# A change to a kernel

A Trainium2 kernel in raw Bass. Each change is traced through the code before it is run; then its result is given, and at the end why.

## The inputs

From the reference program:

~~~python
kernel_name = 'mk_perceiver_d1_seqx_r4_20a85d'
~~~

The reference program's inputs, by name, type and shape:

~~~text
x: float32 [8, 64, 256]
ctx_768: float32 [8, 1601, 192]
mask_BxS2_bk0: bool [8, 1601]
L0_xattn_ln_x_g: float32 [192]
L0_xattn_ln_x_b: float32 [192]
L0_xattn_ln_l_g: float32 [256]
L0_xattn_ln_l_b: float32 [256]
L0_xattn_qn_g: float32 [64]
L0_xattn_kn_g: float32 [64]
L0_xattn_Wq: float32 [256, 256]
L0_xattn_Wkv: float32 [512, 192]
L0_xattn_Wlkv: float32 [512, 256]
L0_xattn_Wo: float32 [256, 256]
L0_xattn_bo: float32 [256]
L0_attn_mu0: float32 [256]
L0_attn_W_x0: float32 [160, 256]
L0_attn_W_x2: float32 [256, 160]
L0_attn_x_bias: float32 [5, 256]
L0_attn_W_r: float32 [128, 256]
L0_attn_W_w1: float32 [64, 256]
L0_attn_W_w2: float32 [128, 64]
L0_attn_b_w2: float32 [128]
L0_attn_W_k: float32 [128, 256]
L0_attn_W_v: float32 [256, 256]
L0_attn_W_g: float32 [256, 256]
L0_attn_bonus: float32 [4, 32]
L0_attn_gn_weight: float32 [256]
L0_attn_gn_bias: float32 [256]
L0_attn_W_o: float32 [256, 256]
L0_ffn_gate_w: float32 [16, 256]
L0_ffn_e_bias: float32 [16]
L0_ffn_gate_proj: float32 [16, 128, 256]
L0_ffn_up_proj: float32 [16, 128, 256]
L0_ffn_down_proj: float32 [16, 256, 128]
L0_ffn_shared_gate_w: float32 [128, 256]
L0_ffn_shared_up_w: float32 [128, 256]
L0_ffn_shared_down_w: float32 [256, 128]
~~~

## The kernel

This version passes the check below. Parts that the changes do not touch are left out, as marked.

~~~python
from contextlib import ExitStack
import numpy as np
import concourse.bass as bass
from concourse import mybir
F32 = mybir.dt.float32
F32R = mybir.dt.float32r
BF16 = mybir.dt.bfloat16
U8 = mybir.dt.uint8
I32 = mybir.dt.int32
ALU = mybir.AluOpType
ACT = mybir.ActivationFunctionType
AX = mybir.AxisListType
P = 128
B, T, D = 8, 64, 256
S, DC = 1601, 192
H, DH = 4, 64
NT = B * T // P
HALF = DC // 2
W = HALF + 1
ROW = DC + 1
MROW = 1680
MPIECE = B * MROW // P
FULL = S // P
TAIL = S - FULL * P
NG = (FULL + 1) // 2 + 1
NPAIR = H // 2
ROWS = W + 1
NE, INTER, TOPK, TOPG, NGRP = 16, 128, 4, 2, 4
LEVELS = 6
LN_EPS = 1e-5
# ... lines 31 to 54 left out
def build(nc, a, out):
    x_dram = a["x"].rearrange("b t d -> (b t) d").rearrange("(i p) d -> p i d", p=P)
    out_dram = out.rearrange("b t d -> (b t) d").rearrange("(i p) d -> p i d", p=P)
    with ExitStack() as ctx:
        def sb(name, shape, dt=F32):
            return ctx.enter_context(nc.sbuf_tensor(name, shape, dt))
        def sem(name):
            return ctx.enter_context(nc.semaphore(name))
        bank = ctx.enter_context(nc.psum_tensor("bank", [P, 8, 512], F32))
        ps = [bank[:, i, :] for i in range(8)]
        y_bank, misc = ps[6], ps[7]
# ... lines 66 to 91 left out
        before = sb("before", [P, NE * NE])
        gbefore = sb("gbefore", [P, 16])
        neg_half = sb("neg_half", [P, 64])
        ones = sb("ones", [P, P])
# ... lines 96 to 121 left out
        X = sb("X", [P, NT, D])
        big = sb("big", [P, NT, D])
# ... lines 124 to 137 left out
        xh = [xh0, xh1, xh2, xh3]
        *sn, at = carve(at, *[(P, FULL + 2, D)] * 2)
        vlat, qb, part_max, at = carve(at, (P, NT, D), (P, B * NPAIR, P), (P, 2, D))
        xn, wkv_raw, wq, wlkv, qk, _ = carve(at_temp, (P, NT, D), (HALF, 2, 2 * D), (P, 2, D), (P, 2, 2 * D), (P, 2, NT, D))
        klT = big[:].rearrange("p i d -> p (i d)").rearrange("p (a k) -> p a k", a=NPAIR)
        wkT = sb("wkT", [P, NPAIR, 194])
        cst = sb("cst", [P, 2, 2, 6])
        cmv = sb("cmv", [P, 2, FULL + 1, 2])
        cve = sb("cve", [P, 2, FULL + 1])
        crs = sb("crs", [P, 2, FULL + 1])
        csd = sb("csd", [P, FULL + 1])
        cguard = sb("cguard", [P, 2, FULL + 1])
# ... lines 150 to 157 left out
        ysb, olat, yT, diag, mbc, row_max_part, _ = carve(0, (P, NPAIR, ROW), (P, NPAIR, P), (W, 2, NPAIR, P), (P, NPAIR, P), (P, D), (P, D), of=side)
        wt, xpb, fe, _ = carve(0, (65, B * T), (32, B * T), (P, 12, NT, NE), of=side)
# ... lines 160 to 164 left out
        aT, sgb, _ = carve(at_mixed, (P, NT, H, P), (P, NT, D))
        sil0, sil1, inter0, inter1, at_pw = carve(at_mixed, *[(P, B * T)] * 4)
        sil, inter = [sil0, sil1], [inter0, inter1]
        pw, _ = carve(at_pw, (P, 2, NT * NE * NE))
        pw = [pw[:, k].rearrange("p (i a b) -> p i a b", i=NT, a=NE) for k in range(2)]
        *tmix, at = carve(at_tmix, *[(P, B * T)] * 2)
        on, _ = carve(at_tmix - 2 * 2 * B * T, (P, NT, D))
        rblk1, _ = carve(at_tmix, (P, NT, H, P // 2))
        xpa, rT, rkT, ew, vn, sg, ex, ruk, rblk0, at = carve(
            at, (P, B * T), (P, B * T), (P, B * T), (P, NT, 128), (P, NT, D), (P, NT, D), (P, LEVELS, B * T), (P, B * T), (P, NT, H, P // 2))
        rblk = [rblk0, rblk1]
        acc = ex[:, 0:2, :].rearrange("p a (i d) -> p (a i) d", d=D)
        dcoef = sb("dcoef", [P, NT, 4])
        hs = sb("hs", [P, 4, NT * H])
# ... lines 179 to 185 stand in the diff
        tok_T = sem("tok_T"); tok_T_evac = sem("tok_T_evac")
        wkv_scaled = sem("wkv_scaled"); wkv_sums = sem("wkv_sums"); wkv_ready = sem("wkv_ready"); keyq_const = sem("keyq_const"); qkg_ready = sem("qkg_ready"); wk_split = sem("wk_split")
        wkT_mm = sem("wkT_mm"); wkT_evac = sem("wkT_evac")
        lat_mm = sem("lat_mm"); vlat_mm = sem("vlat_mm"); vlat_evac = sem("vlat_evac")
        lat_sq = sem("lat_sq"); lat_ss = sem("lat_ss"); lat_r = sem("lat_r"); lat_n = sem("lat_n")
        lat_nT = sem("lat_nT"); lat_nT_evac = sem("lat_nT_evac"); lat_kT_evac = sem("lat_kT_evac")
        fold_mm = sem("fold_mm"); fold_high = sem("fold_high"); fold_low = sem("fold_low")
        refold_mm = sem("refold_mm"); refold_high = sem("refold_high"); refold_low = sem("refold_low")
        cstat = sem("cstat"); caggr = sem("caggr"); ctx_ready = sem("ctx_ready")
        sdT_mm = sem("sdT_mm"); sdT_evac = sem("sdT_evac")
        xs_split = sem("xs_split"); xs_rest = sem("xs_rest")
        k_mm = sem("k_mm"); k_sq = sem("k_sq"); k_ss = sem("k_ss"); k_r = sem("k_r"); s_norm = sem("s_norm"); s_max = sem("s_max")
# ... lines 198 to 204 stand in the diff
        wx2_zero = sem("wx2_zero"); wx2_in = sem("wx2_in"); mu_mm = sem("mu_mm"); mu_use = sem("mu_use"); mixed_even = sem("mixed_even"); mixed_odd = sem("mixed_odd")
        r_mm = sem("r_mm"); r_evac = sem("r_evac"); kk_mm = sem("kk_mm"); kk_evac = sem("kk_evac")
        w1_mm = sem("w1_mm"); w1_act = sem("w1_act"); w2_mm = sem("w2_mm"); w2_act = sem("w2_act")
        v_mm = sem("v_mm"); v_evac = sem("v_evac"); g_mm = sem("g_mm"); g_act = sem("g_act")
        e_mm = sem("e_mm"); e_act = sem("e_act"); ruk_ready = sem("ruk_ready"); dc_mm = sem("dc_mm")
        left_ready = sem("left_ready"); right_ready = sem("right_ready"); r_zero = sem("r_zero"); a_first = sem("a_first"); a_last = sem("a_last"); v_centred = sem("v_centred"); a_mm = sem("a_mm"); a_pick = sem("a_pick")
        av_mm = sem("av_mm"); vec = sem("vec"); o_gain = sem("o_gain"); o_sq = sem("o_sq")
# ... lines 212 to 215 left out
        gu_mm = sem("gu_mm"); silu = sem("silu"); inter_ready = sem("inter_ready"); down_mm = sem("down_mm"); acc_done = sem("acc_done")
        pool_tick = sem("pool_tick"); vec_tick = sem("vec_tick")
        def rows(t):
            return P if t < FULL else TAIL
        def tiles(g):
            return [2 * g, 2 * g + 1] if 2 * g + 1 < FULL else [2 * g]
        def shape(n):
# ... lines 223 to 236 stand in the diff
        def normed(n):
            return sum(hi - lo for lo, hi in NORMS[:n + 1])
        def kn_sq(i):
# ... lines 240 to 249 stand in the diff
                sp.dma_start(ctxT[b % 2][0:HALF, :, 0:S], a["p_ctxT"][b].rearrange("(c p) s -> p c s", p=HALF)).then_inc(ctxT_in[b % 2], 16)
                if b == 0:
                    sp.wait_ge(mask_ready, 1)
                sp.dma_start(ctxT[b % 2][W:W + 1, 1, :].rearrange("o (p m) -> o p m", m=MPIECE),
                             mask_flat[b * P // B:(b + 1) * P // B, :]).then_inc(ctxT_in[b % 2], 16)
            def spread_sd(b):
                sp.wait_ge(sdT_evac, b + 1)
                sp.dma_start(ctxT[b % 2][HALF:W, 1, 0:(FULL + 1) * P].rearrange("o (t p) -> o t p", p=P), sdT[:]).then_inc(sd_in[b % 2], 16)
            for dst, src in ((ident[:], a["c_ident"]), (cols[:], a["v_cols"]), (lnx[:], a["v_lnx"])):
                sp.dma_start(dst, src).then_inc(setup_in, 16)
# ... lines 260 to 283 stand in the diff
                        (bo[:], a["L0_xattn_bo"].rearrange("(o d) -> o d", o=1)),
                        (sums[:], a["c_sums"]), (pick[:], a["c_pick"]), (headsel[:], a["c_head"]),
                        (wx0[:], a["t_W_x0"].rearrange("(c p) n -> p c n", p=P)),
# ... lines 287 to 321 left out
        def _(pool):
            tick = [0]
            def then(ins):
                tick[0] += 1
                ins.then_inc(pool_tick, 1)
                pool.wait_ge(pool_tick, tick[0])
# ... lines 328 to 331 left out
            then(pool.memset(cmv[:].rearrange("p a t k -> p (a t k)"), 1.0))
            for i in (0, 1):
                then(pool.memset(xh[i][:, :, DC:DC + 1], 1.0))
            pool.memset(qb[:], 0.0).then_inc(pool_const, 1)
            pool.wait_ge(pool_const, 1)
            def rstd(n):
                lo, hi = NORMS[n]
# ... lines 339 to 353 stand in the diff
            def latent_rms(half):
                pool.wait_ge(lat_ss, 4 * (half + 1))
                of_half = lambda v: v[:].rearrange("p (j x) -> p j x", j=2)[:, :, 2 * H * half:2 * H * (half + 1)]
                then(pool.tensor_scalar(of_half(qkr), of_half(qkss), 1.0 / DH, 1e-16, ALU.mult, ALU.max))
                pool.tensor_tensor(of_half(qkr), of_half(qkr), neg_half[:, 0:4 * H].rearrange("p (j x) -> p j x", j=2), ALU.pow).then_inc(lat_r, 1)
            def split_rest(n):
                b, g = divmod(n, NG)
                pool.wait_ge(xs_split, n + 1)
                k = 256 if g < NG - 1 else TAIL
                pool.tensor_tensor(xs_low[n % 3][:, :, 0:k], ctxT[b % 2][:, :, 256 * g:256 * g + k], xs_high[n % 3][:, :, 0:k].bitcast(F32), ALU.subtract).then_inc(xs_rest, 1)
            def key_scales(n):
                pool.wait_ge(k_ss, n + 1)
                r, k = shape(n)
                pool.tensor_tensor(kr[0:r, n % 2, 0:k], kg_[0:r, n % 2, 0:k], neg_half[0:r, 0:4 * k].rearrange("p (t h) -> p t h", h=H), ALU.pow).then_inc(k_r, 1)
            mask_bias()
# ... lines 369 to 375 stand in the diff
            for u in range(groups):
# ... lines 377 to 383 stand in the diff
                    pool.wait_ge(lat_nT, 4)
# ... lines 385 to 392 stand in the diff
            pool.wait_ge(o_evac, 2 * B)
            pool.wait_ge(ln_rstd, 4)
            then(pool.memset(wt[64:65, :], 1.0))
# ... lines 396 to 432 left out
            for h in range(2):
                pool.wait_ge(gn_var, h + 1)
                part = slice(2 * H * h, 2 * H * (h + 1))
# ... lines 436 to 445 left out
        def _(pe):
            def mm(out_, l, r, start=True, stop=True, shared=False):
                return nc.tensor.matmul(out_, l, r, start=start, stop=stop, skip_group_check=shared)
# ... lines 449 to 479 left out
            def turn_queries():
                pe.wait_ge(lat_n, 2)
                for j in range(2):
                    for pair in range(NPAIR):
                        for i in range(NT):
                            last = nc.tensor.transpose(ps[LATENT_BANK[2 * j + pair]][:, i * P:(i + 1) * P], qk[:, j, i, pair * P:(pair + 1) * P], ident[:])
                        last.then_inc(lat_nT, 1)
            def turn_key_weights():
                pe.wait_ge(wkv_ready, 3)
                for pair in range(NPAIR):
                    for c in range(2):
                        last = nc.tensor.transpose(ps[4][:, pair * 194 + c * HALF:pair * 194 + c * HALF + HEIGHT[c]],
# ... lines 492 to 500 stand in the diff
                pe.wait_ge(wkT_evac, 1)
                pe.wait_ge(lat_nT_evac, 1)
                pe.wait_ge(sdT_evac, 1)
                for pair in range(NPAIR):
# ... lines 505 to 511 stand in the diff
                last.then_inc(refold_mm, 1)
            def keys(n):
                b, g = divmod(n, NG)
# ... lines 515 to 519 left out
                    pe.wait_ge(vlat_evac, 2)
                if g == 0 and b >= 4:
# ... lines 522 to 527 stand in the diff
                        for c in range(2):
                            d = DEPTH[c]
                            last = mm(bank[0:rows(t), key_banks(n) + i, :], x_[n % 3][0:d, c, i * P:i * P + rows(t)],
                                      keyq[0:d, c, w_, 0:slot + 1:slot, :], s == 0 and c == 0, s == 2 and c == 1)
                last.then_inc(k_mm, 1)
# ... lines 533 to 555 stand in the diff
            def spread_max(b):
                pe.wait_ge(max_diag, b + 1)
                mm(misc[:, 0:D], ones[:], diag[:].rearrange("p j k -> p (j k)")).then_inc(mbc_mm, 1)
            def context_sum(m):
                b, g = divmod(m, NG)
                pe.wait_ge(exp_done, m + 1)
                if g == 0 and b:
                    pe.wait_ge(y_evac, b)
# ... lines 564 to 574 stand in the diff
                if b + 1 < B:
                    pe.wait_ge(mbc_evac, b + 2)
# ... lines 577 to 587 stand in the diff
                last.then_inc(yT_mm, 1)
            def head_out(b):
                pe.wait_ge(yT_evac, 2 * (b + 1))
                for pair in range(NPAIR):
                    to = misc[:, pair * P:(pair + 1) * P]
                    v = slice(D + pair * P, D + (pair + 1) * P)
                    mm(to, wkv[0:HALF, 0, v], yT[0:HALF, 0, pair, :], True, False)
                    mm(to, wkv[0:W, 1, v], yT[0:W, 1, pair, :], False, False)
                    last = mm(to, olat[:, pair, :], ident[:], False, True)
                last.then_inc(o_mm, 1)
            def project(i, to):
# ... lines 599 to 605 stand in the diff
                if i % 2:
                    last.then_inc(res_mm, 1)
            def turn_tokens(k, to):
                pe.wait_ge(ln_out, normed(2 + k))
                for i in (2 * (k % 2), 2 * (k % 2) + 1):
                    for c in range(2):
                        last = nc.tensor.transpose(to[:, c * 2 * P + (i % 2) * P:c * 2 * P + (i % 2 + 1) * P], big[:, i, c * P:(c + 1) * P], ident[:])
                last.then_inc(tok_T, 1)
            def first_rates(half):
                part = slice(half * 2 * P, (half + 1) * 2 * P)
# ... lines 616 to 628 left out
            turn_sd(0)
            turn_queries()
            fold_queries()
            for u in range(steps):
# ... lines 633 to 666 stand in the diff
                i = ORDER[k]
                for c in range(2):
# ... lines 669 to 671 left out
                    if i < 4:
                        mm(ps[s % 4][:], wx2a[:, i, c * P:(c + 1) * P], xpa[:]).then_inc(mu_mm, 1)
# ... lines 674 to 809 left out
        def _(act):
            A = nc.scalar.activation
# ... lines 812 to 822 left out
            def evac_queries():
                act.wait_ge(qkg_ready, 1)
                for pair in range(NPAIR):
                    act.wait_ge(lat_nT, pair + 1)
                    for h in range(2):
                        part = slice(h * DH, (h + 1) * DH)
# ... lines 829 to 832 left out
            def fold_high_part(j):
                pair, c = divmod(j, 2)
                act.wait_ge(fold_mm, j + 1)
                A(keyq[0:HEIGHT[c], c, 0, 1:5, pair * P:(pair + 1) * P], ps[FOLD_BANK[j]][0:HEIGHT[c], :].rearrange("p (b q) -> p b q", b=4), ACT.Copy).then_inc(fold_high, 1)
            def refold_high_part(b):
                act.wait_ge(refold_mm, b - 3)
                for c in range(2):
                    last = A(keyq[0:HEIGHT[c], c, 0, b % 4 + 1, :], misc[0:HEIGHT[c], 2 * c * P:2 * (c + 1) * P], ACT.Copy)
                last.then_inc(refold_high, 1)
            def evac_sd(b):
                act.wait_ge(sdT_mm, b + 1)
                if b:
                    act.wait_ge(sd_in[(b - 1) % 2], 16 * ((b - 1) // 2 + 1))
                A(sdT[:], (misc if b else ps[5])[0:FULL + 1, 0:P], ACT.Copy).then_inc(sdT_evac, 1)
            def split_high(n):
                b, g = divmod(n, NG)
                if g == 0:
                    act.wait_ge(ctxT_in[b % 2], 32 * (b // 2 + 1))
                    act.wait_ge(sd_in[b % 2], 16 * (b // 2 + 1))
# ... lines 852 to 854 left out
                k = 256 if g < NG - 1 else TAIL
                A(xs_high[n % 3][:, :, 0:k], ctxT[b % 2][:, :, 256 * g:256 * g + k], ACT.Copy).then_inc(xs_split, 1)
# ... lines 857 to 863 stand in the diff
                act.wait_ge(k_mm, n + 1)
                if n >= 2:
                    act.wait_ge(k_ss, n - 1)
                r, k = shape(n)
                A(ksq[n % 2][0:r, 0:k, :], bank[0:r, key_banks(n):key_banks(n) + k, 0:D], ACT.Square).then_inc(k_sq, 1)
            def exponentials(m):
                b, g = divmod(m, NG)
                act.wait_ge(shifted, m + 1)
                v = sn[b % 2]
                if g < NG - 1:
# ... lines 874 to 880 stand in the diff
                    act.wait_ge(shifted, NG * b)
# ... lines 882 to 891 stand in the diff
                    A(yT[0:HEIGHT[c], c, :, :], misc[0:HEIGHT[c], 2 * c * P:2 * (c + 1) * P].rearrange("p (j q) -> p j q", j=NPAIR), ACT.Copy).then_inc(yT_evac, 1)
            def evac_heads(b):
                act.wait_ge(o_mm, b + 1)
                for h in range(2):
                    part = slice(h * DH, (h + 1) * DH)
                    A(oT[part, :, b * T:(b + 1) * T], misc[part, 0:2 * P].rearrange("p (j k) -> p j k", j=NPAIR)[:, :, h * T:(h + 1) * T], ACT.Copy).then_inc(o_evac, 1)
            def evac_tokens(k, bank):
                act.wait_ge(tok_T, 2 + k)
                A(xT[:, :, (k % 2) * 2 * P:(k % 2 + 1) * 2 * P], bank[:].rearrange("p (c k) -> p c k", c=2), ACT.Copy).then_inc(tok_T_evac, 1)
            def first_tanh(half):
                part = slice(half * 2 * P, (half + 1) * 2 * P)
# ... lines 903 to 909 left out
            A(wkT[:, :, 0:2 * HALF + 1], ps[4][:, 0:388].rearrange("p (j k) -> p j k", j=NPAIR)[:, :, 0:2 * HALF + 1], ACT.Copy).then_inc(wkT_evac, 1)
            evac_values(0)
            evac_values(1)
            evac_sd(0)
            evac_queries()
            split_high(0)
            for j in range(4):
# ... lines 917 to 946 stand in the diff
            act.wait_ge(r_mm, 1)
            A(rT[:], ps[4][:], ACT.Copy).then_inc(r_evac, 1)
            act.wait_ge(w2_mm, 1)
            A(ew[:], ps[7][:], ACT.Exp).then_inc(w2_act, 1)
            act.wait_ge(kk_mm, 1)
            A(rkT[:], ps[6][:], ACT.Copy).then_inc(kk_evac, 1)
# ... lines 953 to 981 left out
            for half in range(2):
                evac_tokens(2 + half, ps[half])
                part = slice(half * 2 * P, (half + 1) * 2 * P)
# ... lines 985 to 1001 left out
        def _(dve):
            V = nc.vector
            tick = [0]
            def then(ins):
                tick[0] += 1
                ins.then_inc(vec_tick, 1)
                dve.wait_ge(vec_tick, tick[0])
            def norm_stats(n, src):
                lo, hi = NORMS[n]
# ... lines 1011 to 1016 left out
            def norm_apply(n, src, dst):
                dve.wait_ge(ln_rstd, n + 1)
                for i in range(*NORMS[n]):
                    V.tensor_scalar(dst[:, i, :], src[:, i, :], mv[:, i, 0:1], rs[:, i:i + 1], ALU.subtract, ALU.mult).then_inc(ln_out, 1)
            def norm_tokens(n, src, dst):
                norm_stats(n, src)
                norm_apply(n, src, dst)
# ... lines 1024 to 1039 stand in the diff
                sq = kn_sq(i).rearrange("p (j h d) -> p j h d", j=2, h=H)
                for j in range(2):
                    V.tensor_reduce(qkss[:, (j * NT + i) * H:(j * NT + i + 1) * H], sq[:, j], AX.X, ALU.add).then_inc(lat_ss, 1)
# ... lines 1043 to 1056 left out
            def fold_low_part(j):
                pair, c = divmod(j, 2)
                dve.wait_ge(fold_high, j + 1)
                part = slice(pair * P, (pair + 1) * P)
                V.tensor_tensor(keyq[0:HEIGHT[c], c, 1, 1:5, part], ps[FOLD_BANK[j]][0:HEIGHT[c], :].rearrange("p (b q) -> p b q", b=4),
                                keyq[0:HEIGHT[c], c, 0, 1:5, part].bitcast(F32), ALU.subtract).then_inc(fold_low, 1)
            def refold_low_part(b):
                dve.wait_ge(refold_high, b - 3)
                for c in range(2):
                    last = V.tensor_tensor(keyq[0:HEIGHT[c], c, 1, b % 4 + 1, :], misc[0:HEIGHT[c], 2 * c * P:2 * (c + 1) * P],
                                           keyq[0:HEIGHT[c], c, 0, b % 4 + 1, :].bitcast(F32), ALU.subtract)
                last.then_inc(refold_low, 1)
            def key_sums(n):
                dve.wait_ge(k_sq, n + 1)
                if n >= 2:
                    dve.wait_ge(k_r, n - 1)
                r, k = shape(n)
# ... lines 1074 to 1087 stand in the diff
                                kr[0:r, n % 2, 0:k].unsqueeze(3).broadcast_to([r, k, H, T]), ALU.mult).then_inc(s_norm, 1)
            def running_max(n):
                b, g = divmod(n, NG)
                v = sn[b % 2]
# ... lines 1092 to 1094 left out
                if g > 1:
                    dve.wait_ge(s_max, NG * b + g - 1)
                if g == 1:
                    V.tensor_tensor(part_max[:], v[:, 0:2, :], v[:, 2:4, :], ALU.max).then_inc(s_max, 1)
                elif g < NG - 1:
                    V.tensor_tensor(part_max[:], part_max[:], v[:, 2 * g:2 * g + 2, :], ALU.max).then_inc(s_max, 1)
# ... lines 1101 to 1107 stand in the diff
                    V.tensor_tensor(row_max_part[:], part_max[:, 0, :], part_max[:, 1, :], ALU.max).then_inc(max_ready, 1)
            def max_diagonal(b):
                dve.wait_ge(maxT_mm, b + 1)
                then(V.tensor_reduce(qmax[:], misc[:, 0:D].rearrange("p (j k) -> p j k", j=NPAIR), AX.X, ALU.max))
                V.tensor_tensor(diag[:], ident[:].unsqueeze(1).broadcast_to([P, NPAIR, P]), qmax[:].unsqueeze(2).broadcast_to([P, NPAIR, P]), ALU.mult).then_inc(max_diag, 1)
            def shift_scores(m):
                b, g = divmod(m, NG)
                if g == 0:
                    dve.wait_ge(mbc_evac, b + 1)
                v = sn[b % 2]
                if g < NG - 1:
# ... lines 1119 to 1125 stand in the diff
                then(V.tensor_reduce(lsum[:], y[:, :, DC:ROW + 1], AX.X, ALU.add))
                then(V.reciprocal(rl[:], lsum[:]))
# ... lines 1128 to 1133 stand in the diff
                V.tensor_tensor(olat[:], misc[:, 0:2 * P].rearrange("p (j d) -> p j d", j=NPAIR), rl[:].unsqueeze(2).broadcast_to([P, NPAIR, P]), ALU.mult).then_inc(olat_evac, 1)
            def residual_stats(half, from_):
                tl = slice(2 * half, 2 * half + 2)
                dve.wait_ge(res_mm, half + 1)
                V.tensor_tensor(X[:, tl, :], X[:, tl, :], from_.rearrange("p (i d) -> p i d", i=2), ALU.add).then_inc(res_add, 1)
                dve.wait_ge(res_add, half + 1)
                norm_stats(2 + half, X)
            def differences(half):
                dve.wait_ge(tok_T_evac, 3 + half)
                part = slice(half * 2 * P, (half + 1) * 2 * P)
# ... lines 1144 to 1181 left out
            for n in range(2, NG):
                group_stats(n)
            for i in range(NT):
                latent_sums(i)
            scale_latents(0)
            scale_latents(1)
# ... lines 1188 to 1218 stand in the diff
                for c in range(2):
                    s = 2 * k + c
# ... lines 1221 to 1223 left out
                    V.scalar_tensor_tensor(tmix[c][:], ps[s % 4][:], xbias[:, c, i:i + 1], delta[:, c, :], ALU.add, ALU.mult).then_inc(mu_use, 1)
# ... lines 1225 to 1231 left out
            def right_side(lv):
# ... lines 1233 to 1236 left out
                for h in range(H):
                    part = slice(32 * h, 32 * h + 32)
# ... lines 1239 to 1260 left out
            def gate(half):
                part = slice(2 * H * half, 2 * H * (half + 1))
# ... lines 1263 to 1298 left out
            for half in range(2):
                dve.wait_ge(x_high, half + 1)
                part = slice(half * 2 * P, (half + 1) * 2 * P)
# ... lines 1302 to 1407 left out
~~~

## The check

Each version is built for the chip and then run in the instruction-level simulator with its race detector on. The run must end, and the outputs must be finite and agree with the reference within bounds. A version can fail by a data race, a semaphore race, a deadlock, NaN or inf, wrong values, a read of memory that it has not written, or a refusal by the build. The simulator fills memory that was never written with NaN and refuses most reads of bytes that still belong to an earlier tile.

## Change 1, to the kernel above

~~~diff
--- before.py
+++ after.py
@@ -179,7 +179,7 @@
         fg = sb("fg", [P, 8, NT, NGRP])
         gw = sb("gw", [P, 3, NT, 16])
         x_in = sem("x_in"); lat_in = sem("lat_in"); setup_in = sem("setup_in"); mixer_in = sem("mixer_in"); expert_in = sem("expert_in")
-        ctx_in = [sem(f"ctx_in{i}") for i in range(4)]; ctxT_in = [sem(f"ctxT_in{i}") for i in range(2)]; sd_in = [sem(f"sd_in{i}") for i in range(2)]
+        ctx_in = [[sem(f"ctx_in{i}_{k}") for k in range(2)] for i in range(4)]; ctxT_in = [sem(f"ctxT_in{i}") for i in range(2)]; sd_in = [sem(f"sd_in{i}") for i in range(2)]
         mask_in_sem = sem("mask_in_sem"); stored = sem("stored")
         pool_const = sem("pool_const"); mask_ready = sem("mask_ready")
         ln_stats = sem("ln_stats"); ln_aggr = sem("ln_aggr"); ln_rstd = sem("ln_rstd"); ln_out = sem("ln_out")
@@ -198,7 +198,7 @@
         ls_mm = sem("ls_mm"); ls_evac = sem("ls_evac")
         max_ready = sem("max_ready"); maxT_mm = sem("maxT_mm"); max_diag = sem("max_diag"); mbc_mm = sem("mbc_mm"); mbc_evac = sem("mbc_evac")
         shifted = sem("shifted"); exp_done = sem("exp_done")
-        y_mm = sem("y_mm"); y_evac = sem("y_evac"); olat_mm = sem("olat_mm"); olat_evac = sem("olat_evac")
+        y_part = sem("y_part"); y_mm = sem("y_mm"); y_evac = sem("y_evac"); olat_mm = sem("olat_mm"); olat_evac = sem("olat_evac")
         yT_mm = sem("yT_mm"); yT_evac = sem("yT_evac"); o_mm = sem("o_mm"); o_evac = sem("o_evac")
         res_mm = sem("res_mm"); res_add = sem("res_add")
         d_ready = sem("d_ready"); xx_ready = sem("xx_ready"); xp_mm = sem("xp_mm"); xp_act = sem("xp_act")
@@ -223,14 +223,19 @@
             g = n % NG
             return rows(2 * g), len(tiles(g))
         groups = B * NG
-        SHIFT = NG + 1
-        SUM = NG + 2
-        steps = groups + NG + 4
+        LEAD = NG + 5
+        SHIFT = NG + 2
+        SUM = NG + 3
+        steps = groups + 2 * NG
         def lat_rows(b):
             return slice(T * (b % 2), T * (b % 2) + T)
+        def lat_tile(b):
+            return sn[(b // 2) % 2][lat_rows(b), FULL + 1, :]
         def key_banks(n):
             return (2, 4, 0)[n % 3]
         FOLD_BANK = (4, 5, 2, 3)
+        def spare_bank(b):
+            return ps[key_banks(b * NG - 1) + 1] if b else misc
         block = ctx.enter_context(nc.Block())
         ORDER = [1, 0, 2, 3, 4]
         NORMS = [(0, NT), (0, NT), (0, 2), (2, 4), (0, 2), (2, 4)]
@@ -240,10 +245,12 @@
             return sn[1][:, 2 * i:2 * i + 2, :].rearrange("p a d -> p (a d)")
         @block.sync
         def _(sp):
-            def load_context(b, lo=0, hi=FULL, tail=True):
+            def load_context(b, part):
                 full = a["ctx_768"][b, 0:FULL * P, :].rearrange("(p t) d -> p t d", t=FULL)
-                sp.dma_start(xh[b % 4][:, lo:hi, 0:DC], full[:, lo:hi, :]).then_inc(ctx_in[b % 4], 16)
-                sp.dma_start(xh[b % 4][0:TAIL, FULL, 0:DC], a["ctx_768"][b, FULL * P:S, :]).then_inc(ctx_in[b % 4], 16)
+                lo, hi = ((0, 6), (6, FULL))[part]
+                sp.dma_start(xh[b % 4][:, lo:hi, 0:DC], full[:, lo:hi, :]).then_inc(ctx_in[b % 4][part], 16)
+                if part:
+                    sp.dma_start(xh[b % 4][0:TAIL, FULL, 0:DC], a["ctx_768"][b, FULL * P:S, :]).then_inc(ctx_in[b % 4][1], 16)
             def load_turned(b):
                 if b >= 2:
                     sp.wait_ge(xs_rest, NG * (b - 1))
@@ -260,24 +267,30 @@
             sp.dma_start(X[:], x_dram).then_inc(x_in, 16)
             sp.dma_start(wkv_raw[:], a["t_Wkv"].rearrange("(c p) n -> p c n", p=HALF)).then_inc(setup_in, 16)
             sp.dma_start(mask_in[:], a["p_mask"]).then_inc(mask_in_sem, 16)
-            load_context(0)
+            load_context(0, 0)
+            load_context(0, 1)
             sp.dma_start(wq[:], a["t_Wq"].rearrange("(c p) n -> p c n", p=P)).then_inc(lat_in, 16)
             sp.dma_start(wlkv[:], a["t_Wlkv"].rearrange("(c p) n -> p c n", p=P)).then_inc(lat_in, 16)
             sp.wait_ge(pool_const, 1)
             load_turned(0)
-            load_context(1)
+            load_context(1, 0)
+            load_context(1, 1)
             spread_sd(0)
             for b in range(B):
+                if b + 2 < B:
+                    if b + 2 >= 4:
+                        sp.wait_ge(y_part, NG * (b - 2) + 3)
+                    else:
+                        sp.wait_ge(fold_mm, 4)
+                        sp.wait_ge(lat_nT, 4)
+                        sp.wait_ge(vlat_mm, 2)
+                    load_context(b + 2, 0)
                 if b + 1 < B:
                     load_turned(b + 1)
                 if b + 2 < B:
                     if b + 2 >= 4:
-                        sp.wait_ge(y_mm, b - 1)
-                    else:
-                        sp.wait_ge(fold_mm, 4)
-                        sp.wait_ge(lat_nT, 4)
-                        sp.wait_ge(vlat_mm, 2)
-                    load_context(b + 2)
+                        sp.wait_ge(y_part, NG * (b - 1))
+                    load_context(b + 2, 1)
                 if b == 0:
                     for dst, src in (
                         (wo[:], a["t_Wo"].rearrange("(c p) n -> p c n", p=P)),
@@ -339,15 +352,17 @@
                 pool.wait_ge(ln_aggr, n + 1)
                 then(pool.tensor_scalar(rs[:, lo:hi], mv[:, lo:hi, 1], LN_EPS, None, ALU.add))
                 pool.tensor_tensor(rs[:, lo:hi], rs[:, lo:hi], neg_half[:, 0:hi - lo], ALU.pow).then_inc(ln_rstd, 1)
-            def context_scales(b):
-                pool.wait_ge(caggr, b + 1)
+            def context_scales(b, part):
+                pool.wait_ge(caggr, 2 * b + part + 1)
                 k = b % 2
-                then(pool.tensor_scalar(cve[:, k], cmv[:, k, :, 1], LN_EPS, None, ALU.add))
-                then(pool.tensor_tensor(crs[:, k], cve[:, k], neg_half[:, 0:FULL + 1], ALU.pow))
-                then(pool.tensor_scalar(cguard[:, k], cve[:, k], 1e-16, None, ALU.mult))
-                if b:
+                of = slice(0, 6) if part == 0 else slice(6, FULL + 1)
+                n = of.stop - of.start
+                then(pool.tensor_scalar(cve[:, k, of], cmv[:, k, of, 1], LN_EPS, None, ALU.add))
+                then(pool.tensor_tensor(crs[:, k, of], cve[:, k, of], neg_half[:, 0:n], ALU.pow))
+                then(pool.tensor_scalar(cguard[:, k, of], cve[:, k, of], 1e-16, None, ALU.mult))
+                if b and part == 0:
                     pool.wait_ge(sdT_mm, b)
-                pool.tensor_tensor(csd[:], cve[:, k], crs[:, k], ALU.mult).then_inc(ctx_ready, 1)
+                pool.tensor_tensor(csd[:, of], cve[:, k, of], crs[:, k, of], ALU.mult).then_inc(ctx_ready, 1)
             def mask_bias():
                 pool.wait_ge(mask_in_sem, 16)
                 pool.tensor_scalar(mask_flat[:], mask_in[:], 1.0, -MASKED, ALU.subtract, ALU.mult).then_inc(mask_ready, 1)
@@ -369,7 +384,8 @@
             rstd(0)
             rstd(1)
             then(pool.memset(wx2a[:], 0.0))
-            context_scales(0)
+            context_scales(0, 0)
+            context_scales(0, 1)
             latent_rms(0)
             latent_rms(1)
             split_rest(0)
@@ -377,7 +393,11 @@
                 b, g = divmod(u, NG)
                 if u + 1 < groups:
                     split_rest(u + 1)
+                if g == 2 and b + 1 < B:
+                    context_scales(b + 1, 1)
                 key_scales(u)
+                if g == 0 and b + 1 < B:
+                    context_scales(b + 1, 0)
                 if u == 0:
                     pool.wait_ge(fold_mm, 4)
                     pool.wait_ge(vlat_mm, 2)
@@ -385,8 +405,6 @@
                     for i in (2, 3):
                         last = pool.memset(xh[i][:, :, DC:DC + 1], 1.0)
                     last.then_inc(wx2_zero, 1)
-                if g == 4 and b + 1 < B:
-                    context_scales(b + 1)
                 if u == 6 * NG + 1:
                     rstd(2)
             rstd(3)
@@ -492,9 +510,13 @@
                                                    wkv[0:HEIGHT[c], c, pair * P:(pair + 1) * P], ident[0:HEIGHT[c], 0:HEIGHT[c]])
                 last.then_inc(wkT_mm, 1)
             def turn_sd(b):
-                pe.wait_ge(ctx_ready, b + 1)
-                if b:
-                    pe.wait_ge(ls_evac, b)
+                pe.wait_ge(ctx_ready, 2 * (b + 1))
+                if b == 1:
+                    pe.wait_ge(ls_evac, 1)
+                elif b == 2:
+                    pe.wait_ge(mbc_evac, 1)
+                elif b:
+                    pe.wait_ge(olat_evac, b - 2)
                 to = misc if b else ps[5]
                 nc.tensor.transpose(to[0:FULL + 1, 0:P], csd[:], ident[:]).then_inc(sdT_mm, 1)
             def fold_queries():
@@ -505,7 +527,10 @@
                     for c in range(2):
                         mm(ps[FOLD_BANK[2 * pair + c]][0:HEIGHT[c], :], wkT[:, pair, c * HALF:c * HALF + HEIGHT[c]], qb[:, pair:pair + 4 * NPAIR:NPAIR, :]).then_inc(fold_mm, 1)
             def refold_queries(b):
-                pe.wait_ge(sdT_evac, b - 1)
+                if b == 4:
+                    pe.wait_ge(sdT_evac, 3)
+                else:
+                    pe.wait_ge(o_evac, 2 * (b - 4))
                 for c in range(2):
                     for pair in range(NPAIR):
                         last = mm(misc[0:HEIGHT[c], (2 * c + pair) * P:(2 * c + pair + 1) * P], wkT[:, pair, c * HALF:c * HALF + HEIGHT[c]], qb[:, b * NPAIR + pair, :])
@@ -522,6 +547,8 @@
                     pe.wait_ge(refold_low, b - 3)
                 if n >= 3:
                     pe.wait_ge(s_norm, n - 2)
+                if g == 2 and b:
+                    pe.wait_ge(ls_evac, b + 1)
                 slot = b % 4 + 1
                 for i, t in enumerate(tiles(g)):
                     for s, (x_, w_) in enumerate(((xs_high, 0), (xs_low, 0), (xs_high, 1))):
@@ -533,23 +560,21 @@
             def latent_scores(b):
                 if b == 0:
                     pe.wait_ge(lat_kT_evac, 1)
-                elif b == 1:
-                    pe.wait_ge(mbc_evac, 1)
-                else:
-                    pe.wait_ge(o_evac, 2 * (b - 1))
                 for pair in range(NPAIR):
-                    last = mm(misc[lat_rows(b), pair * P:(pair + 1) * P], klT[:, pair, b * T:(b + 1) * T], qb[:, b * NPAIR + pair, :])
+                    last = mm(spare_bank(b)[lat_rows(b), pair * P:(pair + 1) * P], klT[:, pair, b * T:(b + 1) * T], qb[:, b * NPAIR + pair, :])
                 last.then_inc(ls_mm, 1)
             def turn_max(b):
                 pe.wait_ge(max_ready, b + 1)
-                if 1 <= b <= 4:
+                if b == 0:
+                    pe.wait_ge(sdT_evac, 2)
+                elif b <= 4:
                     pe.wait_ge(refold_low, b)
                 elif b == 5:
                     pe.wait_ge(res_add, 1)
-                elif b == B - 1:
+                elif b == 6:
                     pe.wait_ge(tok_T_evac, 3)
                 else:
-                    pe.wait_ge(sdT_evac, b + 2)
+                    pe.wait_ge(o_evac, 12)
                 for pair in range(NPAIR):
                     last = nc.tensor.transpose(misc[:, pair * P:(pair + 1) * P], row_max_part[:, pair * P:(pair + 1) * P], ident[:])
                 last.then_inc(maxT_mm, 1)
@@ -564,11 +589,12 @@
                 for t in tiles(g):
                     r = rows(t)
                     for pair in range(NPAIR):
-                        mm(y_bank[:, pair * D:pair * D + ROW], sn[b % 2][0:r, t, pair * P:(pair + 1) * P], xh[b % 4][0:r, t, :],
+                        last = mm(y_bank[:, pair * D:pair * D + ROW], sn[b % 2][0:r, t, pair * P:(pair + 1) * P], xh[b % 4][0:r, t, :],
                            t == 0 and pair == 0, False, shared=True)
+                last.then_inc(y_part, 1)
                 if g == NG - 1:
                     for pair in range(NPAIR):
-                        last = mm(y_bank[:, pair * D + ROW:pair * D + ROW + 1], sn[b % 2][lat_rows(b), FULL + 1, pair * P:(pair + 1) * P], ones[lat_rows(b), 0:1],
+                        last = mm(y_bank[:, pair * D + ROW:pair * D + ROW + 1], lat_tile(b)[:, pair * P:(pair + 1) * P], ones[lat_rows(b), 0:1],
                                   False, pair == NPAIR - 1, shared=True)
                     last.then_inc(y_mm, 1)
             def latent_out(b):
@@ -577,11 +603,13 @@
                 else:
                     pe.wait_ge(o_evac, 2 * b)
                 for pair in range(NPAIR):
-                    last = mm(misc[:, pair * P:(pair + 1) * P], sn[b % 2][lat_rows(b), FULL + 1, pair * P:(pair + 1) * P], vlat[lat_rows(b), b // 2, pair * P:(pair + 1) * P])
+                    last = mm(misc[:, pair * P:(pair + 1) * P], lat_tile(b)[:, pair * P:(pair + 1) * P], vlat[lat_rows(b), b // 2, pair * P:(pair + 1) * P])
                 last.then_inc(olat_mm, 1)
             def turn_sum(b):
                 pe.wait_ge(y_evac, b + 1)
                 pe.wait_ge(olat_evac, b + 1)
+                if b + 3 < B:
+                    pe.wait_ge(sdT_evac, b + 4)
                 for c in range(2):
                     for pair in range(NPAIR):
                         last = nc.tensor.transpose(misc[0:HEIGHT[c], (2 * c + pair) * P:(2 * c + pair + 1) * P], ysb[:, pair, c * HALF:c * HALF + HEIGHT[c]], ident[:])
@@ -599,7 +627,6 @@
                 pe.wait_ge(o_evac, 4 * (i + 1))
                 if i == 0:
                     pe.wait_ge(mixer_in, MIXER)
-                    pe.wait_ge(sdT_evac, 7)
                 for c in range(NPAIR):
                     mm(to, oT[:, c, i * P:(i + 1) * P], wo[:, c, :], c == 0, False)
                 last = mm(to, ones_row, bo[:], False, True)
@@ -633,34 +660,35 @@
                 b, g = divmod(u, NG)
                 if u < groups:
                     keys(u)
-                if g == 0 and 1 <= b <= B:
-                    turn_max(b - 1)
-                if g == 2 and 2 <= b <= B + 1:
-                    turn_sum(b - 2)
-                if g == 3 and 2 <= b <= B + 1:
-                    head_out(b - 2)
-                if g == 4 and b < B:
+                if g == 0 and b < B:
                     latent_scores(b)
-                if g == 5 and b + 1 < B:
-                    turn_sd(b + 1)
-                if g == 6 and 1 <= b <= 4:
-                    refold_queries(b + 3)
-                if g == 6 and b == 5:
+                if g == 0 and 2 <= b <= 5:
+                    refold_queries(b + 2)
+                if g == 0 and b == 6:
                     project(0, misc[:, 0:D])
                     project(1, misc[:, D:2 * D])
-                if g == 6 and b == 7:
-                    pe.wait_ge(ls_evac, B)
+                if g == 0 and b == 7:
+                    pe.wait_ge(o_evac, 10)
                     turn_tokens(0, misc)
+                if g == 0 and b == B:
+                    project(2, ps[5][:, 0:D])
+                if g == 3 and 2 <= b <= B + 1:
+                    latent_out(b - 2)
+                if g == 5 and 2 <= b <= B + 1:
+                    turn_sum(b - 2)
+                if g == 6 and 2 <= b <= B + 1:
+                    head_out(b - 2)
                 if 0 <= u - SUM < groups:
                     context_sum(u - SUM)
-                if g == 0 and 1 <= b <= B:
+                if g == 1 and 1 <= b <= B:
+                    turn_max(b - 1)
+                if g == 2 and 1 <= b <= B:
                     spread_max(b - 1)
-                if g == 1 and 2 <= b <= B + 1:
-                    latent_out(b - 2)
-            project(2, ps[4][:, 0:D])
-            project(3, ps[4][:, D:2 * D])
+                if g == 4 and b + 1 < B:
+                    turn_sd(b + 1)
+            project(3, ps[5][:, D:2 * D])
             first_rates(0)
-            turn_tokens(1, ps[5])
+            turn_tokens(1, ps[4])
             first_rates(1)
             pe.wait_ge(xp_act, 4)
             def rates(k):
@@ -857,7 +885,9 @@
             def scale_context(n):
                 b, g = divmod(n, NG)
                 if g == 0:
-                    act.wait_ge(ctx_ready, b + 1)
+                    act.wait_ge(ctx_ready, 2 * b + 1)
+                if g == 3:
+                    act.wait_ge(ctx_ready, 2 * b + 2)
                 for t in tiles(g):
                     A(xh[b % 4][0:rows(t), t, 0:DC], xh[b % 4][0:rows(t), t, 0:DC], ACT.Copy, scale=crs[0:rows(t), b % 2, t:t + 1])
             def square_keys(n):
@@ -874,7 +904,7 @@
                     A(v[:, 2 * g:2 * g + 2, :], v[:, 2 * g:2 * g + 2, :], ACT.Exp).then_inc(exp_done, 1)
                 else:
                     A(v[0:TAIL, FULL, :], v[0:TAIL, FULL, :], ACT.Exp)
-                    A(v[lat_rows(b), FULL + 1, :], v[lat_rows(b), FULL + 1, :], ACT.Exp).then_inc(exp_done, 1)
+                    A(lat_tile(b), lat_tile(b), ACT.Exp).then_inc(exp_done, 1)
             def evac_max(b):
                 act.wait_ge(mbc_mm, b + 1)
                 if b:
@@ -882,10 +912,10 @@
                 A(mbc[:], misc[:, 0:D], ACT.Copy).then_inc(mbc_evac, 1)
             def evac_latent_scores(b):
                 act.wait_ge(ls_mm, b + 1)
-                if b >= 2:
-                    act.wait_ge(olat_mm, b - 1)
-                    act.wait_ge(y_mm, b - 1)
-                A(sn[b % 2][lat_rows(b), FULL + 1, :], misc[lat_rows(b), 0:D], ACT.Copy).then_inc(ls_evac, 1)
+                if b >= 4:
+                    act.wait_ge(olat_mm, b - 3)
+                    act.wait_ge(y_mm, b - 3)
+                A(lat_tile(b), spare_bank(b)[lat_rows(b), 0:D], ACT.Copy).then_inc(ls_evac, 1)
             def evac_turned_sum(b):
                 act.wait_ge(yT_mm, b + 1)
                 for c in range(2):
@@ -917,30 +947,31 @@
                 fold_high_part(j)
             for u in range(steps):
                 b, g = divmod(u, NG)
+                if g == 5 and b + 1 < B:
+                    evac_sd(b + 1)
                 if u + 1 < groups:
                     split_high(u + 1)
                 if u < groups:
                     scale_context(u)
+                if 0 <= u - SUM < groups:
+                    exponentials(u - SUM)
+                if u < groups:
                     square_keys(u)
-                if g == 5 and b + 1 < B:
-                    evac_sd(b + 1)
-                if g == 2 and 2 <= b <= B + 1:
+                if g == 0 and b < B:
+                    evac_latent_scores(b)
+                if g == 0 and 2 <= b <= 5:
+                    refold_high_part(b + 2)
+                if g == 0 and b == 7:
+                    evac_tokens(0, misc)
+                if g == 5 and 2 <= b <= B + 1:
                     evac_turned_sum(b - 2)
-                if g == 3 and 2 <= b <= B + 1:
+                if g == 6 and 2 <= b <= B + 1:
                     evac_heads(b - 2)
-                if g == 4 and b < B:
-                    evac_latent_scores(b)
-                if g == 6 and 1 <= b <= 4:
-                    refold_high_part(b + 3)
-                if g == 6 and b == 7:
-                    evac_tokens(0, misc)
-                if 0 <= u - SHIFT < groups:
-                    exponentials(u - SHIFT)
-                if g == 0 and 1 <= b <= B:
+                if g == 2 and 1 <= b <= B:
                     evac_max(b - 1)
             act.wait_ge(mixer_in, MIXER)
             first_tanh(0)
-            evac_tokens(1, ps[5])
+            evac_tokens(1, ps[4])
             first_tanh(1)
             act.wait_ge(w1_mm, 1)
             A(wt[0:64, :], ps[5][0:64, :], ACT.Tanh).then_inc(w1_act, 1)
@@ -1024,16 +1055,18 @@
             def group_stats(n):
                 b, g = divmod(n, NG)
                 if g == 0:
-                    dve.wait_ge(ctx_in[b % 4], 32 * (b // 4 + 1))
+                    dve.wait_ge(ctx_in[b % 4][0], 16 * (b // 4 + 1))
                     if b >= 2:
-                        dve.wait_ge(ctx_ready, b - 1)
+                        dve.wait_ge(ctx_ready, 2 * (b - 1))
+                if g == 3:
+                    dve.wait_ge(ctx_in[b % 4][1], 32 * (b // 4 + 1))
                 for i, t in enumerate(tiles(g)):
                     last = V.bn_stats(cst[0:rows(t), n % 2, i, :], xh[b % 4][0:rows(t), t, 0:DC])
                 last.then_inc(cstat, 1)
                 dve.wait_ge(cstat, n + 1)
                 for i, t in enumerate(tiles(g)):
                     last = V.bn_aggr(cmv[0:rows(t), b % 2, t, :], cst[0:rows(t), n % 2, i, :])
-                if g == NG - 1:
+                if g in (2, NG - 1):
                     last.then_inc(caggr, 1)
             def latent_sums(i):
                 dve.wait_ge(lat_sq, i + 1)
@@ -1074,14 +1107,14 @@
                 b, g = divmod(n, NG)
                 then(V.tensor_reduce(kss[0:r, n % 2, 0:k].rearrange("p t h -> p (t h)"), ksq[n % 2][0:r, 0:k, :].rearrange("p t (h d) -> p (t h) d", h=H), AX.X, ALU.add))
                 if g == 0:
-                    dve.wait_ge(ctx_ready, b + 1)
+                    dve.wait_ge(ctx_ready, 2 * (b + 1))
                 V.scalar_tensor_tensor(kg_[0:r, n % 2, 0:k], kss[0:r, n % 2, 0:k], 1.0 / DH,
                                        cguard[0:r, b % 2, 2 * g:2 * g + k].unsqueeze(2).broadcast_to([r, k, H]), ALU.mult, ALU.max).then_inc(k_ss, 1)
             def norm_scores(n):
                 b, g = divmod(n, NG)
                 dve.wait_ge(k_r, n + 1)
                 if b >= 2:
-                    dve.wait_ge(y_mm, b - 1)
+                    dve.wait_ge(y_part, n + 1 - 2 * NG)
                 r, k = shape(n)
                 V.tensor_tensor(sn[b % 2][0:r, 2 * g:2 * g + k, :].rearrange("p t (h q) -> p t h q", h=H),
                                 bank[0:r, key_banks(n):key_banks(n) + k, D:2 * D].rearrange("p t (h q) -> p t h q", h=H),
@@ -1101,7 +1134,7 @@
                 else:
                     V.tensor_tensor(part_max[0:TAIL, 0, :], part_max[0:TAIL, 0, :], v[0:TAIL, FULL, :], ALU.max).then_inc(s_max, 1)
                     dve.wait_ge(ls_evac, b + 1)
-                    V.tensor_tensor(part_max[lat_rows(b), 1, :], part_max[lat_rows(b), 1, :], v[lat_rows(b), FULL + 1, :], ALU.max).then_inc(s_max, 1)
+                    V.tensor_tensor(part_max[lat_rows(b), 1, :], part_max[lat_rows(b), 1, :], lat_tile(b), ALU.max).then_inc(s_max, 1)
                     dve.wait_ge(s_max, NG * (b + 1))
                     if b:
                         dve.wait_ge(maxT_mm, b)
@@ -1119,7 +1152,7 @@
                     V.tensor_tensor(v[:, 2 * g:2 * g + 2, :], v[:, 2 * g:2 * g + 2, :], mbc[:].unsqueeze(1).broadcast_to([P, 2, D]), ALU.subtract).then_inc(shifted, 1)
                 else:
                     V.tensor_tensor(v[0:TAIL, FULL, :], v[0:TAIL, FULL, :], mbc[0:TAIL, :], ALU.subtract)
-                    V.tensor_tensor(v[lat_rows(b), FULL + 1, :], v[lat_rows(b), FULL + 1, :], mbc[lat_rows(b), :], ALU.subtract).then_inc(shifted, 1)
+                    V.tensor_tensor(lat_tile(b), lat_tile(b), mbc[lat_rows(b), :], ALU.subtract).then_inc(shifted, 1)
             def evac_sum(b):
                 dve.wait_ge(y_mm, b + 1)
                 y = y_bank.rearrange("p (j d) -> p j d", j=NPAIR)
@@ -1128,6 +1161,7 @@
                 if b:
                     dve.wait_ge(yT_mm, b)
                 V.tensor_tensor(ysb[:], y[:, :, 0:ROW], rl[:].unsqueeze(2).broadcast_to([P, NPAIR, ROW]), ALU.mult).then_inc(y_evac, 1)
+            def evac_latent_out(b):
                 dve.wait_ge(olat_mm, b + 1)
                 if b:
                     dve.wait_ge(o_mm, b)
@@ -1188,31 +1222,35 @@
             evac_latent_keys()
             for j in range(4):
                 fold_low_part(j)
-            for n in range(NG, NG + 3):
+            for n in range(NG, LEAD):
                 group_stats(n)
             for u in range(steps):
                 b, g = divmod(u, NG)
+                if u == 6 * NG + 1:
+                    residual_stats(0, misc)
+                if u == 6 * NG + 3:
+                    norm_apply(2, X, big)
+                if g != 2 and 0 <= u - SHIFT < groups:
+                    shift_scores(u - SHIFT)
+                if u < groups:
+                    key_sums(u)
                 if g == 2 and 2 <= b <= B + 1:
                     evac_sum(b - 2)
-                if u == 6 * NG:
-                    residual_stats(0, misc)
-                if u < groups:
-                    key_sums(u)
-                if g == 0 and 1 <= b <= B:
+                if g == 3 and 2 <= b <= B + 1:
+                    evac_latent_out(b - 2)
+                if g == 1 and 1 <= b <= B:
                     max_diagonal(b - 1)
-                if u + NG + 3 < groups:
-                    group_stats(u + NG + 3)
-                if u == 7 * NG + 5:
-                    norm_apply(2, X, big)
-                if 0 <= u - SHIFT < groups:
+                if g == 2 and 0 <= u - SHIFT < groups:
                     shift_scores(u - SHIFT)
+                if u + LEAD < groups:
+                    group_stats(u + LEAD)
                 if u < groups:
                     norm_scores(u)
                     running_max(u)
-                if g == 6 and 1 <= b <= 4:
-                    refold_low_part(b + 3)
+                if g == 0 and 2 <= b <= 5:
+                    refold_low_part(b + 2)
             differences(0)
-            residual_stats(1, ps[4])
+            residual_stats(1, ps[5])
             norm_apply(3, X, big)
             differences(1)
             for k, i in enumerate(ORDER):
~~~

### Trace

**Step 1, the hunks in order.**
- Semaphores: `ctx_in` becomes four pairs; `y_part` is new.
- Constants: FULL=12, TAIL=65, NG=7, groups=56. LEAD=12, SHIFT=9, SUM=10, steps=70.
- `lat_tile(b)` selects `sn[(b//2)%2]`, tile 13. `spare_bank(b)` selects the second bank of key group 7b-1.
- SP: context loads are split into tiles 0..5 and 6..12, gated by `y_part`.
- Pool: `context_scales` is in two parts, at g==0 and g==2; `caggr` and `ctx_ready` count two per batch.
- PE: new waits in `turn_sd`, `refold_queries`, `keys`, `turn_max` and `turn_sum`. `latent_scores` moves from g==4 to g==0; refold, project and token turns move to g==0; project(2) uses ps[5], turn_tokens(1) uses ps[4].
- ACT: `exponentials` now uses SUM; evacuations are reordered.
- DVE: stats lead by 12, `evac_latent_out` is split off, `norm_scores` waits on `y_part`, the residual moves to u=43, and `norm_apply(2, X, big)` moves from u=54 to u=45.

**Step 2, context loads.** Is xh overwritten too early? load_context(4,0) waits `y_part` 3, which means context_sum(0..2) and tiles 0..5 of batch 0. load_context(4,1) waits 7, the whole batch. Statistics for n=28 wait `ctx_in[0][0]` at 32, and n=31 waits `ctx_in[0][1]` at 64. One load of part 0 adds 16, so batch 4 needs 32 and `16 * (b // 4 + 1)` gives 32. Part 1 adds 32 per batch, and its wait is 32·2=64. These are full totals of the outstanding DMAs, so no partial count satisfies them.

**Step 3, does SP stall?** In iteration 2, `y_part` 3 comes at u=12, `xs_rest` 14 at about u=13 and `y_part` 7 at u=16. DVE asks for n=28 at u=16 and n=31 at u=19. In iteration 1, spread_sd(2) needs evac_sd(2), ACT u=12. No cycle appears.

**Step 4, scales.** `caggr` increments at g=2 and g=6, so batch b part p waits 2b+p+1. For batch 1, part 0 needs n=9, which runs before the loop (LEAD=12); part 1 needs n=13, DVE u=1, and Pool asks at u=2. Part 0 overwrites `crs[(b+1)%2]` after key_scales(7b). That waits `k_ss`, which follows ACT's scaling of the previous batch. `csd` is protected by `pool.wait_ge(sdT_mm, b)`. ACT waits 2b+1 at g=0 and 2b+2 at g=3, matching the slices 0:6 and 6:13.

**Step 5, spare bank.** Could latent scores hit a live key bank? For b=1, group 6 gives `key_banks`=2, so the spare is ps[3]. Group 6 has only one tile, in ps[2]. The older group 3 used ps[3], and keys(6) waits `s_norm` 4, meaning group 3 is normalised. The next user, keys(9), has `pe.wait_ge(ls_evac, b + 1)` at g==2. That ordering holds.

**Step 6, lat_tile.** Batches 0,1 use sn[0] rows 0:64 and 64:128; 2,3 use sn[1]; 4 returns to sn[0]. Evacuation of batch 4 waits `olat_mm` 1 and `y_mm` 1, both readers of batch 0. The partitions agree with `ones[lat_rows(b)]` and `vlat[lat_rows(b)]`.

**Step 7, score reuse.** norm_scores(14) waits `y_part` 1, which is context_sum(0), the old reader of those tiles. n=55 waits 42, context_sum(41). Exact.

**Step 8, one middle trip, u=7b+2.** PE runs keys, context_sum(u-10), spread_max. ACT runs exponentials(u-10) before square_keys, then evac_max last. DVE runs key_sums, evac_sum, and only then the shift that waits `mbc_evac`. exponentials(u-10) needs the shift from DVE's previous step. There is no cycle.

**Step 9, misc.** In block b it carries refold (g0), turn_max (g1), spread_max (g2), latent_out (g3), turn_sd (g4), turn_sum (g5), head_out (g6). The gates are `refold_low`, `max_diag`, `mbc_evac`/`o_evac`, `olat_evac`, `sdT_evac` b+4 and `yT_evac`. turn_max(1) at u=15 waits `refold_low` 1, produced at u=14. turn_max(5) at u=43 waits `res_add` 1, issued at the start of DVE step 43, after project at u=42. turn_max(6) at u=50 waits the token evacuation of u=49; turn_max(7) at u=57 waits `o_evac` 12, from u=55.

**Step 10, the moved norm_apply.** Is `big` free at u=45? The kernel binds `klT = big[:]...rearrange("p (a k) -> p a k", a=NPAIR)`. Each pair occupies 512 columns, so pair 0 is exactly big tiles 0 and 1, and pair 1 is tiles 2 and 3. `norm_apply(2, X, big)` uses `NORMS[2]`=(0,2) and writes both of pair 0's tiles at u=45.
Who still reads klT? `if g == 0 and b < B: latent_scores(b)` gives batches 0..7 at u=0,7,...,49. Batch 6 reads at u=42. Batch 7 reads `klT[:, pair, 448:512]` at u=49, four steps after the overwrite. For pair 0 this is big tile 1, columns 192:256, now layer-normed token data. No printed line rewrites the latent keys.
In the version before, norm_apply came at u=54 and latent_scores(7) at u=53.

**Step 11, race or wrong value?** Batch 6's read precedes the write: DVE has passed key_sums(44), whose `k_sq` follows keys(44), issued by PE after latent_scores(6), and matmuls complete in order. Batch 7's read follows the write: keys(49) waits `s_norm` 47, from norm_scores(46), which DVE runs after norm_apply, and VectorE is strict FIFO. The accesses are ordered, in the wrong direction for the data. The bytes are finite and were written, so neither NaN nor an unwritten read results.

**Step 12, effect.** Heads 0 and 1 of batch 7 get scores for their 64 latent keys from unrelated numbers. These enter the row maximum, exponentials, denominator and latent output. The max subtraction keeps everything finite. The error passes through the residual and then top-k routing, where small changes can flip experts.

**Step 13, the tail.** project(2) at u=56 takes ps[5]; keys(55) uses only ps[4], and the earlier group 52 was normalised before keys(55). context_sum(55) falls at u=65, evac_sum(7) at u=65, latent_out(7) at u=66, turn_sum(7) at u=68 and head_out(7) at u=69. All fit into 70 steps.

**Step 14, weighing.** The one fault found is certain on every schedule: token norms replace pair 0 of klT before batch 7's latent scores. No printed wait makes it hang or race. The forecast is finite wrong values in batch 7, with the remaining doubt being whether the error exceeds the bounds.

Verdict before the run: it gives wrong values (chance of passing: 8 in 100).

### Result

The version failed with a data race.

~~~text
PsumBankConflict: PSUM bank conflict (core 0): PE WRITE(bank) and the earlier Activation READ(bank) both use PSUM bank 7, partitions 0-31, and nothing orders them: the earlier instruction is Activation instruction #257 and engine PE is only synchronized with Activation instructions through #255.
Prior Instruction I-3348 : ACT Activation wait:S[o_mm]>=4 out=[dt.float32@oT_set+192:[[1024, 64], [512, 2], [1, 64]]] in=[dt.float32@bank_set+3584:[[4096, 64], [128, 2], [1, 64]], 0, 1, 0] func=ActivationFunctionType.Copy  update:S[o_evac]++1
Current Instruction I-1698 :  PE Matmult wait:S[mixer_in]>=336 out=[dt.float32@bank_set+3584:[[4096, 128], [1, 256]]] in=[dt.float32@wo_set:[[512, 128], [1, 256]], dt.float32@oT_set:[[1024, 128], [1, 128]]] start_tensor_calc=True stop_tensor_calc=False tile_size=(128, 128) tile_position=(0, 0) 
~~~

## Trying a fix

The current instruction is `project(0, misc[:, 0:D])` at u=42, writing bank 7. The earlier one, with `o_mm` >= 4 and output offset 192, is the first half of `evac_heads(3)`, placed at u=41 and reading that bank. `project(0)` waits `o_evac` 4, the heads of batches 0 and 1; two increments per batch make batch 3 end at 8. Only `project(1)` waits 8. The change put the projections straight after `head_out(3)`, so 4 covers the operand `oT` but not the bank. The repair must supply `o_evac` 8 before the first write; the call site is right because the bank is chosen there. The token turn already has its matching wait, 10. A separate order fault is the one of step 10: `norm_apply(2, X, big)` at u=45 replaces latent keys that `latent_scores(7)` reads at u=49. It must follow `ls_mm` 8.

~~~diff
--- before.py
+++ after.py
@@ -666,4 +666,5 @@
                     refold_queries(b + 2)
                 if g == 0 and b == 6:
+                    pe.wait_ge(o_evac, 8)
                     project(0, misc[:, 0:D])
                     project(1, misc[:, D:2 * D])
@@ -1229,5 +1230,6 @@
                 if u == 6 * NG + 1:
                     residual_stats(0, misc)
-                if u == 6 * NG + 3:
+                if u == 7 * NG:
+                    dve.wait_ge(ls_mm, B)
                     norm_apply(2, X, big)
                 if g != 2 and 0 <= u - SHIFT < groups:
~~~

Both halves of `evac_heads(3)` now precede the projection, and ACT issues them at u=41 without needing it. At u=49 PE issues `latent_scores(7)` before `turn_tokens(0, misc)`, so DVE can pass `ls_mm` 8, normalise, and release the turn through `ln_out`. Nothing those scores need comes from DVE step 49, so no cycle appears. The remaining risk is another bank or overlay conflict later in the run, partly behind left-out lines. Chance of passing: 77 in 100.

The patched version passed the check.

The pass bears out the wait of 8 for bank 7; the patched version was not run on a chip. The wait cures the bank fault, giving up only the overlap of `project(0)` with `evac_heads(3)`. The `klT` hunk cures the overwrite by the code, but no run tested it alone. It gives back four steps of the earlier `norm_apply`, and PE's token turn now waits within step u=49 for DVE. No further place in the printed lines shows the slip; the left-out lines cannot be checked here.

## Why change 1 failed

By the Trainium skill's PSUM page, two engines need ordering per bank and quadrant. Before the change, `latent_scores(5)` waited for `o_evac` 8 ahead of the projections. On a chip an overlap risks status 1004, wrong reads, and columns overwritten before the copy.

For `klT` the rule is that a buffer may be rewritten only after its last reader. Before the change a chain of waits kept it. PE issued `latent_scores(7)` at u=53, ahead of `keys(54)`, and DVE's `key_sums(54)` waited through `k_sq` for those keys before `norm_apply` ran in the same step, u=54.

The trace in hindsight. Step 9 is the failure. It listed the users of `misc` as refold, turn_max, spread_max and so on, naming project only in passing: "issued at the start of DVE step 43, after project at u=42". It never asked what ordered project's first write after `head_out(3)`, one step earlier. Evaluating `4 * (i + 1)` against the increments due after `evac_heads(3)` would have shown it, as would the deleted wait in `latent_scores`, which step 1 mentioned only as a move.

Steps 10 and 11 found another fault that stands in the code. The first run stopped before its wrong values could show, and the patched version mends it, so its effect was never seen alone. Step 14 erred in saying that no printed wait makes the version race, and the verdict of wrong values named a fault that the run never reached.

To carry over. When a change moves users of a shared PSUM bank or deletes their waits, list the bank's users again in new issue order, and check each first write against the last read's semaphore count. A wait sized for an operand need not cover the destination: here 4 was too low for `project(0)`, while the 8 of `project(1)` would have been enough.
